# A change to a kernel

A Trainium2 kernel in raw Bass. Each change is traced through the code before it is run; then its result is given, and at the end why.

## The inputs

The reference program's inputs, by name, type and shape:

~~~text
L0_attn_hidden_states: float32 [4, 512, 512]
L0_attn_attention_mask: int32 [2, 1024]
L0_attn_ln_g: float32 [512]
L0_attn_ln_b: float32 [512]
L0_attn_Wq: float32 [512, 512]
L0_attn_bq: float32 [512]
L0_attn_Wqa: float32 [512, 512]
L0_attn_bqa: float32 [512]
L0_attn_Wk: float32 [512, 512]
L0_attn_bk: float32 [512]
L0_attn_Wka: float32 [512, 512]
L0_attn_bka: float32 [512]
L0_attn_Wv: float32 [512, 512]
L0_attn_bv: float32 [512]
L0_ffn_gate_w: int32 [2048, 512]
L0_ffn_gate_scale: float32 [2048]
L0_ffn_up_w: int32 [2048, 512]
L0_ffn_up_scale: float32 [2048]
L0_ffn_down_w: int32 [512, 2048]
L0_ffn_down_scale: float32 [512]
L1_attn_Wq: float32 [512, 2048]
L1_attn_Wk: float32 [512, 2048]
L1_attn_Wv: float32 [512, 2048]
L1_attn_Wz: float32 [512, 2048]
L1_attn_Wa: float32 [512, 16]
L1_attn_Wb: float32 [512, 16]
L1_attn_conv_q_w: float32 [2048, 4]
L1_attn_conv_k_w: float32 [2048, 4]
L1_attn_conv_v_w: float32 [2048, 4]
L1_attn_norm_w: float32 [2048]
L1_attn_Wout: float32 [2048, 512]
L1_ffn_Wg: float32 [8, 512, 512]
L1_ffn_Wu: float32 [8, 512, 512]
L1_ffn_Wd: float32 [8, 512, 512]
L1_ffn_Wr: float32 [512, 8]
L1_ffn_temperature: float32 [1]
~~~

## The kernel

This version passes the check below. Parts that the changes do not touch are left out, as marked.

~~~python
import math
from contextlib import ExitStack, contextmanager
import numpy as np
import concourse.bass as bass
from concourse import mybir
F32 = mybir.dt.float32
F32R = mybir.dt.float32r
I32 = mybir.dt.int32
ALU = mybir.AluOpType
ACT = mybir.ActivationFunctionType
AX = mybir.AxisListType
P = 128
BATCH, SEQ, HID = 4, 512, 512
TOK = BATCH * SEQ
KC = HID // P
NTT = TOK // P
TPB = SEQ // P
# ... lines 18 to 27 left out
def product(pe, out, left, right, first=True, last=True):
    n = len(left)
    for k in range(n):
# ... lines 31 to 33 left out
        done = pe.matmul(out, ll, rh, start=False, stop=last and k == n - 1)
# ... lines 35 to 44 left out
def wait_apart(eng, sem, value):
    eng.wait_ge(sem, value)
    if not isinstance(value, int):
        eng.nop(nofuse=True)
class Chain:
    def __init__(self, eng, sem, base=0, apart=False):
        self.eng, self.sem, self.n, self.base, self.apart = eng, sem, 0, base, apart
    def link(self, ins):
        ins.then_inc(self.sem, 1)
        self.n += 1
        (wait_apart if self.apart else type(self.eng).wait_ge)(self.eng, self.sem, self.base + self.n)
# ... lines 56 to 59 left out
class Norm(Part):
    def __init__(self, nc, ctx, name, mem, rows=None, banks=None, normalise=True, rms=None, store=None):
        sem = Sems(nc, name)
        self.mem, self.normalise, self.turn, self.rms, self.store = mem, normalise, banks is not None, rms, store
# ... lines 64 to 68 left out
        if rms:
# ... lines 70 to 72 left out
            self.s_root = sem("root")
            self.s_res = sem("res")
# ... lines 75 to 81 left out
        self.s_turn = sem("turn")
# ... lines 83 to 87 left out
    def load(self, sp, g):
        for t in range(TPB):
            sp.dma_start(self.res[t], self.saved[:, bass.ds((g * TPB + t) * HID, HID)]).then_inc(self.s_res, 16)
# ... lines 91 to 93 left out
    def sync(self, sp):
# ... lines 95 to 98 left out
        if self.store is not None:
# ... lines 100 to 104 left out
            sp.wait_ge(self.s_store, 16 * BATCH)
    def statistics(self, dve, g):
        if self.rms:
            wait_apart(dve, self.s_res, (g + 1) * (16 * TPB))
            for t in range(TPB):
                dve.scalar_tensor_tensor(self.row(g, t), self.row(g, t), self.ms[:, bass.ds(g * TPB + t, 1)],
                                         self.res[t], op0=ALU.mult, op1=ALU.add).then_inc(self.s_sum, 1)
# ... lines 112 to 118 left out
        dve.tensor_scalar(self.std[:, :], self.mv[:, :, 1], LN_EPS, None, ALU.add).then_inc(self.s_var, 1)
    def normalised(self, dve, g, t, out):
        return dve.tensor_scalar(out, self.row(g, t), self.mv[:, t, 0:1], self.rstd[:, t:t + 1],
                                 ALU.subtract, ALU.mult)
# ... lines 123 to 127 left out
    def vector(self, dve):
        dve.sem_inc(self.s_lo, TPB)
        if self.rms:
            dve.tensor_reduce(self.ms[:, :], self.ssum.rearrange("p (j h) -> p j h", h=HEADS), AX.X,
                              ALU.add).then_inc(self.s_ms, 1)
            dve.wait_ge(self.s_ms, 1)
            dve.tensor_scalar(self.ms[:, :], self.ms[:, :], 1.0 / (HEADS * HDIM), RMS_EPS,
                              ALU.mult, ALU.add).then_inc(self.s_ms, 1)
# ... lines 136 to 146 left out
        with dve.Fori(0, BATCH - 1) as g:
# ... lines 148 to 156 left out
        for t in range(TPB):
            remainder(BATCH - 1, t)
# ... lines 159 to 163 left out
    def root(self, pool, g):
        wait_apart(pool, self.s_var, g + 1)
        pool.tensor_tensor(self.rstd[:, :], self.std[:, :], self.mem["minus_half"][:, 0:TPB],
                           ALU.pow).then_inc(self.s_std, 1)
    def gpsimd(self, pool):
# ... lines 169 to 172 left out
        if self.normalise:
            with pool.Fori(0, BATCH) as g:
                self.root(pool, g)
    def scalar(self, act):
        if self.turn:
            with act.Fori(0, BATCH) as g:
# ... lines 179 to 184 left out
    def tensor(self, pe):
        if self.turn:
            with pe.Fori(0, BATCH) as g:
# ... lines 188 to 195 left out
def gated_units(nc, name, mem, w_gate, w_up, w_down, units, before, name_after, scales=None, expert_weight=None,
                store=None):
    x_tok, xT_hi, xT_lo = mem["x_tok"], mem["xT_hi"], mem["xT_lo"]
    quantised = scales is not None
    with phase(nc) as ctx:
        sem = Sems(nc, name)
        def sb(what, shape, dt=F32):
            return ctx.enter_context(nc.sbuf_tensor(f"{name}_{what}", shape, dt))
        def bank(what):
            return ctx.enter_context(nc.psum_tensor(f"{name}_{what}", [P, 512], F32))
# ... lines 206 to 220 left out
        G = [bank(f"G{r}") for r in range(2)]
        U = [bank(f"U{r}") for r in range(2)]
        D = [bank(f"D{r}") for r in range(TPB)]
# ... lines 224 to 232 left out
        s_hhi = sem("hhi")
        s_hlo = sem("hlo")
# ... lines 235 to 241 left out
        after = Norm(nc, ctx, name_after, mem, store=store)
        NB = 2
        CH = FPU * BATCH
        def rotated(eng, before, body):
            before()
            with eng.Fori(0, units // 2 - 1) as i:
                body(i, False)
            body(units // 2 - 1, True)
        def weight_split_hi(act, pair, u, p):
            for m in range(3):
                if quantised:
                    act.wait_ge(s_deq, u * 3 + (m + 1))
                elif m == 0:
                    act.wait_ge(s_raw[p], pair * 48 + 48)
                act.activation(w_hi[p][m][:, :], flat[p][m], ACT.Copy).then_inc(s_whi, 1)
        with nc.Block() as block:
            @block.sync
            def _(sp):
                if quantised:
                    for t, src in ((scale_gate, scales[0]), (scale_up, scales[1]), (scale_down, scales[2])):
                        sp.dma_start(t[:, :], src).then_inc(s_const, 16)
                def load(u, p):
                    for m, w in enumerate((w_gate, w_up, w_down)):
                        src = w[u, :, :] if isinstance(u, int) else w[bass.ds(u, 1), :, :].rearrange("a p n -> (a p) n")
                        sp.dma_start(raw[p][m][:, :], src).then_inc(s_raw[p], 16)
# ... lines 267 to 273 left out
                with sp.Fori(1, units // 2) as i:
# ... lines 275 to 279 left out
            def _(pe):
                for part in ahead:
                    part.tensor(pe)
                pe.sem_inc(s_ahead, 1)
                pe.sem_inc(s_d, 2 * TPB)
                def gate_up(u, t, p):
# ... lines 286 to 288 left out
                    for f in range(FPU):
# ... lines 290 to 292 left out
                        for m, (out, done) in enumerate(((G, s_g), (U, s_u))):
# ... lines 294 to 296 left out
                            product(pe, out[f][:, :], left, right).then_inc(done, 1)
                def down(u, t, p):
                    s = u * BATCH + t
                    pe.wait_ge(s_hlo, s * FPU + 2 + FPU)
                    for tt in range(TPB):
                        pe.wait_ge(s_acc, s * TPB + (tt + 1))
                        at = slice(tt * P, (tt + 1) * P)
                        left = [(in_hi[t % 2][:, f, at], in_lo[t % 2][:, f, at]) for f in range(FPU)]
# ... lines 305 to 307 left out
                def body(i, last):
                    steps = [(2 * i + p, t, p) for p in range(2) for t in range(BATCH)]
                    for n, step in enumerate(steps):
# ... lines 311 to 314 left out
                        down(*step)
                rotated(pe, lambda: gate_up(0, 0, 0), body)
            @block.scalar
            def _(act):
# ... lines 319 to 326 left out
                def step(u, t, p):
                    for f in range(FPU):
                        r = u * CH + (t * FPU + f)
                        act.wait_ge(s_g, r + 1)
                        wait_apart(act, s_h, r + 1)
                        if quantised:
                            sc = scale_gate[:, bass.ds(u * FPU + f, 1)]
                            act.activation(gated[f][:, :], G[f][:, :], ACT.Silu, scale=sc).then_inc(s_silu, 1)
                        else:
                            act.activation(gated[f][:, :], G[f][:, :], ACT.Silu).then_inc(s_silu, 1)
                        act.wait_ge(s_h, r + 3)
                        act.wait_ge(s_d, (u * BATCH + t) * TPB + TPB)
                        act.activation(in_hi[t % 2][:, f, :], inner[f][:, :], ACT.Copy).then_inc(s_hhi, 1)
                def body(i, last):
                    for p in range(2):
                        for t in range(BATCH):
                            step(2 * i + p, t, p)
                            if t == 1 and not (last and p):
                                act.wait_ge(s_d, (2 * i + p) * (BATCH * TPB) + 2 * TPB)
# ... lines 346 to 348 left out
            def _(pool):
                pool.sem_inc(s_hlo, 2)
# ... lines 351 to 358 left out
                def body(i, last):
                    for p in range(2):
                        for t in range(BATCH):
                            for f in range(FPU):
                                r = (2 * i + p) * CH + (t * FPU + f)
                                pool.wait_ge(s_hhi, r + 1)
                                pool.tensor_tensor(in_lo[t % 2][:, f, :], inner[f][:, :],
                                                   f32(in_hi[t % 2][:, f, :]), ALU.subtract).then_inc(s_hlo, 1)
                            if t == 1 and not (last and p):
                                weight_split_lo(2 * i + p + 1, 1 - p)
                            if last and p and t:
                                after.root(pool, t - 1)
                    if last:
                        after.root(pool, BATCH - 1)
                rotated(pool, lambda: None, body)
            @block.vector
            def _(dve):
                dve.sem_inc(s_h, NB)
                dve.sem_inc(s_acc, TPB)
                def dequantise(pair, p):
                    dve.wait_ge(s_raw[p], pair * 48 + 48)
# ... lines 380 to 382 left out
                    for f in range(FPU):
                        last = dve.scalar_tensor_tensor(flat[p][2][:, f * HID:(f + 1) * HID],
                                                        raw[p][2][:, f * HID:(f + 1) * HID], 128.0,
                                                        scale_down[:, :], op0=ALU.subtract, op1=ALU.mult)
                    last.then_inc(s_deq, 1)
                def inner_chunks(u, t, p):
                    for f in range(FPU):
# ... lines 390 to 392 left out
                        dve.wait_ge(s_hlo, r + 1)
                        if quantised:
                            ins = dve.scalar_tensor_tensor(inner[f][:, :], U[f][:, :],
                                                           scale_up[:, bass.ds(u * FPU + f, 1)], gated[f][:, :],
                                                           op0=ALU.mult, op1=ALU.mult)
                        else:
                            ins = dve.tensor_tensor(inner[f][:, :], U[f][:, :], gated[f][:, :], ALU.mult)
                        ins.then_inc(s_h, 1)
                def add(u, t, p, e):
                    for tt in range(TPB):
                        s = (u * BATCH + t) * TPB + tt
# ... lines 404 to 407 left out
                        if expert_weight is None:
                            ins = dve.tensor_tensor(row, D[tt][:, :], row, ALU.add)
                        else:
                            ins = dve.scalar_tensor_tensor(row, D[tt][:, :],
                                                           expert_weight[:, bass.ds(e + j * EXPERTS, 1)], row,
                                                           op0=ALU.mult, op1=ALU.add)
# ... lines 414 to 419 left out
                def rows_done(u, t):
                    dve.wait_ge(s_acc, (u * BATCH + t) * TPB + 2 * TPB)
                    after.rows_done(dve, t)
                def body(i, last):
                    steps = [(2 * i + p, t, p) for p in range(2) for t in range(BATCH)]
                    for n, (u, t, p) in enumerate(steps):
# ... lines 426 to 433 left out
                        add(u, t, p, i)
                    if last:
                        rows_done(u, BATCH - 1)
                rotated(dve, lambda: inner_chunks(0, 0, 0), body)
def until(eng, sem, value):
    if not isinstance(value, int) or value > 0:
        eng.wait_ge(sem, value)
def pooled_attention(nc, mem, x, w, biases):
    x_tok, ident = mem["x_tok"], mem["ident"]
    NAMES = ("q", "qa", "k", "ka", "v")
    SCALE = 1.0 / math.sqrt(HID)
    with phase(nc) as ctx:
        sem = Sems(nc, "pool")
        def sb(what, shape, dt=F32):
            return ctx.enter_context(nc.sbuf_tensor(f"pool_{what}", shape, dt))
        w_hi = {n: sb(f"w{n}_hi", [P, KC, HID], F32R) for n in NAMES}
        w_lo = {n: sb(f"w{n}_lo", [P, KC, HID], F32R) for n in NAMES}
        h_hi, h_lo = sb("h_hi", [P, KC, SEQ], F32R), sb("h_lo", [P, KC, SEQ], F32R)
        m_hi, m_lo = sb("m_hi", [P, KC, SEQ], F32R), sb("m_lo", [P, KC, SEQ], F32R)
        xn = sb("xn", [P, TPB, HID])
        hf = [sb(f"hf{j}", [P, SEQ]) for j in range(2)]
# ... lines 455 to 461 stand in the diff
        stats, mv = sb("stats", [P, TPB, 6]), sb("mv", [P, TPB, 2])
        var, rstd = sb("var", [P, TPB]), sb("rstd", [P, TPB])
        stats2, mv2 = sb("stats2", [P, TPB, 6]), sb("mv2", [P, TPB, 2])
        var2, rstd2 = sb("var2", [P, TPB]), sb("rstd2", [P, TPB])
        banks = [ctx.enter_context(nc.psum_tensor(f"pool_bank{j}", [P, SEQ], F32)) for j in range(4)]
        turned = [ctx.enter_context(nc.psum_tensor(f"pool_turned{j}", [P, TPB, P], F32)) for j in range(2)]
        back = [ctx.enter_context(nc.psum_tensor(f"pool_back{j}", [P, HID], F32)) for j in range(2)]
        G_, B_, BQ, BQA, BK, BKA, BV = (lambda k, n=n: col[:, n * KC + k:n * KC + k + 1] for n in range(7))
        staging = {"q": qf, "k": kf, "qa": mixed, "v": vf, "ka": res}
        ORDER = ("q", "k", "qa", "v", "ka")
# ... lines 472 to 478 left out
        s_ones = sem("ones")
        s_n1 = sem("n1")
        s_r1 = sem("r1")
        s_t = sem("t")
        s_hf = sem("hf")
        s_hhi, s_hlo = sem("hhi"), sem("hlo")
        s_mm = sem("mm")
# ... lines 486 to 511 stand in the diff
                view = x_tok[:, :].rearrange("p (j n) -> p j n", n=HID)
                def row(b):
                    sp.dma_start(view[:, b * TPB:(b + 1) * TPB, :],
                                 x[b, :, :].rearrange("(j p) n -> p j n", p=P)).then_inc(s_x, 16)
                    sp.wait_ge(s_x, (b + 1) * 16)
# ... lines 517 to 523 left out
                for b in range(1, BATCH):
                    row(b)
            @block.tensor
            def _(pe):
                def weights_ready(n):
                    at = ORDER.index(n)
                    pe.wait_ge(s_wlo_p if at % 2 else s_wlo_d, at // 2 + 1)
                def chunks(kind, b, rh, rl):
                    for m in range(KC):
                        at = place(kind, b, m)
                        until(pe, s_ev, at - 3)
                        product(pe, banks[m][:, :],
                                [(w_hi[kind][:, k, m * P:(m + 1) * P], w_lo[kind][:, k, m * P:(m + 1) * P])
                                 for k in range(KC)],
                                [(rh[:, k, :], rl[:, k, :]) for k in range(KC)]).then_inc(s_mm, 1)
                def turn(b):
                    pe.wait_ge(s_n1, b * N1 + N1)
                    for k in range(KC):
                        until(pe, s_hf, b * KC + (k - 1))
# ... lines 543 to 583 stand in the diff
                for n, c in ((0, 3), (1, 5)):
                    act.activation(scaled[:, n * KC:(n + 1) * KC], col[:, c * KC:(c + 1) * KC], ACT.Copy,
                                   scale=SCALE).then_inc(s_scaled, 1)
                act.wait_ge(s_scaled, 2)
                def split_hi(n):
                    act.wait_ge(s_raw[n], 16)
                    act.activation(w_hi[n][:, :, :], staging[n][:, :, :], ACT.Copy).then_inc(s_whi, 1)
                def bank(kind, b, m):
                    act.wait_ge(s_mm, place(kind, b, m) + 1)
                    return banks[m][:, :]
                def turn(b, first=False):
                    for k in range(KC):
                        act.wait_ge(s_t, b * KC + (k + 1))
                        until(act, s_hlo, b * KC + (k - 1))
                        act.activation(hf[k % 2][:, :], turned[k % 2][:, :, :].rearrange("p a b -> p (a b)"),
                                       ACT.Identity, bias=B_(k), scale=G_(k)).then_inc(s_hf, 1)
                        act.wait_ge(s_hf, b * KC + (k + 1))
# ... lines 601 to 652 stand in the diff
                def weight_lo(at):
                    n = ORDER[at]
                    pool.wait_ge(s_whi, at + 1)
                    pool.tensor_tensor(w_lo[n][:, :, :], staging[n][:, :, :], f32(w_hi[n][:, :, :]),
                                       ALU.subtract).then_inc(s_wlo_p, 1)
                def split_lo(hi_sem, lo_sem, hi, lo, src, b):
                    for m in range(KC):
                        pool.wait_ge(hi_sem, b * KC + (m + 1))
                        pool.tensor_tensor(lo[:, m, :], src(m), f32(hi[:, m, :]), ALU.subtract).then_inc(lo_sem, 1)
# ... lines 662 to 688 stand in the diff
                        x_tok[:, bass.ds(b * (TPB * HID) + t * HID, HID)]
                def weight_lo(at):
                    n = ORDER[at]
                    dve.wait_ge(s_whi, at + 1)
                    dve.tensor_tensor(w_lo[n][:, :, :], staging[n][:, :, :], f32(w_hi[n][:, :, :]),
                                      ALU.subtract).then_inc(s_wlo_d, 1)
                def first_norm(b, first=False):
                    wait_apart(dve, s_x, b * 16 + 16)
                    at = b * N1
                    for t in range(TPB):
                        dve.bn_stats(stats[:, t, :], row(b, t)).then_inc(s_n1, 1)
                    for t in range(TPB):
                        wait_apart(dve, s_n1, at + (t + 1))
                        dve.bn_aggr(mv[:, t, :], stats[:, t, :]).then_inc(s_n1, 1)
                    for t in range(TPB):
                        dve.wait_ge(s_n1, at + (TPB + t + 1))
                        dve.tensor_scalar(var[:, t:t + 1], mv[:, t, 1:2], LN_EPS, None, ALU.add).then_inc(s_n1, 1)
                    dve.wait_ge(s_r1, b + 1)
                    if not first:
                        dve.wait_ge(s_t, b * KC)
# ... lines 709 to 733 stand in the diff
                        dve.wait_ge(s_b, b * TPB + (t + 1))
                        dve.tensor_tensor(row(b, t), row(b, t), back[t % 2][:, :], ALU.add).then_inc(s_add, 1)
                        wait_apart(dve, s_add, b * TPB + (t + 3))
                        dve.bn_stats(stats2[:, t, :], row(b, t)).then_inc(s_n2, 1)
                    for t in range(TPB):
                        wait_apart(dve, s_n2, at + (t + 1))
                        dve.bn_aggr(mv2[:, t, :], stats2[:, t, :]).then_inc(s_n2, 1)
                    for t in range(TPB):
                        dve.wait_ge(s_n2, at + (TPB + t + 1))
                        dve.tensor_scalar(var2[:, t:t + 1], mv2[:, t, 1:2], LN_EPS, None, ALU.add).then_inc(s_n2, 1)
                    dve.wait_ge(s_r2, b + 1)
                    for t in range(TPB):
                        dve.tensor_scalar(row(b, t), row(b, t), mv2[:, t, 0:1], rstd2[:, t:t + 1],
                                          ALU.subtract, ALU.mult).then_inc(s_n2, 1)
                def prologue():
                    dve.memset(ones[:, :], 1.0).then_inc(s_ones, 1)
                    dve.wait_ge(s_ones, 1)
# ... lines 751 to 766 stand in the diff
        self.mem, self.w, self.n, self.n_tok = mem, w, n, n_tok
        self.by_token, self.by_feature = by_token, by_feature
        (self.w_hi, self.w_lo), (self.w_f, self.rows) = parts, plain
        self.prod, self.turned = banks
        self.s_w, self.s_hi, self.s_lo = sem("w"), sem("hi"), sem("lo")
        self.s_p = sem("p")
# ... lines 773 to 775 left out
        self.s_out = sem("out")
# ... lines 777 to 784 left out
    def sync(self, sp):
        if self.by_feature is not None:
            with sp.Fori(0, BATCH) as b:
                wait_apart(sp, self.s_r, b + 1)
                sp.dma_start(self.by_feature[:, bass.ds(b * SEQ, SEQ)], self.rows[0:self.n, :]).then_inc(self.s_out, 16)
            sp.wait_ge(self.s_out, 16 * BATCH)
    def vector(self, dve):
        n = self.n_tok
        with dve.Fori(0, BATCH) as b:
# ... lines 794 to 796 left out
        dve.wait_ge(self.s_c, BATCH)
        if self.by_feature is not None:
            dve.wait_ge(self.s_out, 16 * BATCH)
    def scalar(self, act):
        for b in range(BATCH):
            act.wait_ge(self.s_p, b + 1)
            if b:
                act.wait_ge(self.s_t, b)
                if self.by_feature is not None:
                    act.wait_ge(self.s_out, 16 * b)
            act.activation(self.rows, self.prod, ACT.Copy).then_inc(self.s_r, 1)
    def tensor(self, pe):
        xT_hi, xT_lo = self.mem["xT_hi"], self.mem["xT_lo"]
        pe.wait_ge(self.s_lo, 1)
        for b in range(BATCH):
# ... lines 812 to 823 left out
        pe.wait_ge(self.s_c, BATCH)
def lagged_attention(nc, mem, w_heads, w_out, conv, norm_w, tables, band, lag_a, lag_b, saved, before):
# ... lines 826 to 828 left out
    STEPS = HEADS * BATCH
    CONV = LAGS
    SPLIT_AT = {1: (0, 1), 2: (2, 3), 3: (4,)}
    with phase(nc) as ctx:
        sem = Sems(nc, "lag")
        def sb(what, shape, dt=F32):
            return ctx.enter_context(nc.sbuf_tensor(f"lag_{what}", shape, dt))
        def bank(what, shape=(P, SEQ)):
            return ctx.enter_context(nc.psum_tensor(f"lag_{what}", list(shape), F32))
# ... lines 838 to 860 left out
        ones = sb("ones", [P, 1])
        ssum = mem["ssum"]
        A, B = bank("A"), bank("B")
        scores = bank("scores", (P, TPB, 256))
        NORM_AT = 160
        VT, O = bank("VT"), bank("O")
        OP = [bank(f"OP{j}") for j in range(2)]
# ... lines 868 to 884 left out
        s_n2 = sem("n2")
        s_rn = sem("rn")
        s_b = sem("b")
        s_gate = sem("gate")
        s_p1 = sem("p1")
        s_p2 = sem("p2")
# ... lines 891 to 896 left out
        def slots(eng, task):
            def slot(i, c):
                steps = []
                for lag in range(4):
                    ok = not isinstance(i, int) or 0 <= 8 * i + c - lag < STEPS
                    steps.append(Step(i, c - lag) if ok else None)
                task(*steps)
            for c in range(3):
                slot(0, c)
            with eng.Fori(0, STEPS // 8 - 1) as i:
                for c in range(3, 11):
                    slot(i, c)
            for c in range(3, 11):
                slot(STEPS // 8 - 1, c)
        class Step:
            def __init__(self, i, c):
                if not isinstance(i, int):
                    self.s, self.head = i * 8 + c, i * 2 + c // BATCH
                else:
                    self.s, self.head = 8 * i + c, 2 * i + c // BATCH
                self.b, self.buf, self.wbuf = c % BATCH, c % 2, (c // BATCH) % 2
                self.known = isinstance(i, int)
            def past(self, eng, sem_, per=1, back=1):
                until(eng, sem_, (self.s - (back - 1)) * per)
            def past_apart(self, eng, sem_):
                self.past(eng, sem_)
                if not self.known:
                    eng.nop(nofuse=True)
            def now(self, eng, sem_, per=1, part=None):
                eng.wait_ge(sem_, self.s * per + (per if part is None else part))
        def next_head(st):
            return not st.known or st.head + 1 < HEADS
        def at(t, col):
            return t[:, bass.ds(col, 1)]
        with nc.Block() as block:
            @block.sync
            def _(sp):
                def load(head):
                    one = slice(head, head + 1) if isinstance(head, int) else bass.ds(head, 1)
# ... lines 936 to 941 left out
                for t, src in ((cos_sin[:, :, :].rearrange("p a n -> p (a n)"), tables), (band_t[:, :], band),
                               (conv_t[:, :], conv), (norm_t[:, :], norm_w)):
                    sp.dma_start(t, src).then_inc(s_const, 16)
# ... lines 945 to 947 left out
                def task(f, l1, l2, l3):
                    if f:
# ... lines 950 to 954 left out
                        src = lag_b[slice(row, row + 1) if isinstance(row, int) else bass.ds(row, 1),
                                    f.b * SEQ:(f.b + 1) * SEQ]
                        sp.dma_start(b_row[:, 0:SEQ], src.to_broadcast([P, SEQ])).then_inc(s_b, 16)
# ... lines 958 to 967 left out
            def _(pe):
                def projection(st, n, out, done):
                    cols = slice(st.b * SEQ, (st.b + 1) * SEQ)
                    product(pe, out[:, :],
                            [(w_hi[st.wbuf][:, n, k, :], w_lo[st.wbuf][:, n, k, :]) for k in range(KC)],
                            [(xT_hi[:, k, cols], xT_lo[:, k, cols]) for k in range(KC)]).then_inc(done, 1)
# ... lines 974 to 979 left out
                def task(f, l1, l2, l3):
# ... lines 981 to 988 left out
                    if l2:
                        l2.now(pe, s_p2)
# ... lines 991 to 1021 left out
                    if l1:
                        l1.now(pe, s_sqr, 2)
                        l1.past(pe, s_p1)
                        for n in range(2):
                            for t in range(TPB):
                                col = NORM_AT + n * TPB + t
                                pe.matmul(scores[:, 0, col:col + 1], squares[:, n, t * P:(t + 1) * P], ones[:, :],
# ... lines 1029 to 1047 left out
            def _(act):
                def split_hi(head, buf, mats):
                    act.wait_ge(s_raw, head * 32 + 32)
                    for n in mats:
                        if n < 4:
                            act.activation(w_hi[buf][:, n, :, :], raw[:, n, :, :], ACT.Copy).then_inc(s_whi, 1)
                        else:
                            act.activation(wo_hi[buf][:, :], raw_out[:, :], ACT.Copy).then_inc(s_whi, 1)
# ... lines 1056 to 1058 left out
                split_hi(0, 0, range(5))
# ... lines 1060 to 1062 left out
                def task(f, l1, l2, l3):
                    if f:
                        for n, (done, src, out) in enumerate(((s_q, A, s_sq), (s_k, B, s_sk))):
                            f.now(act, done)
                            f.past(act, s_cqk, 8, 2)
                            act.activation(act_in[n][f.buf][:, PAD:], src[:, :], ACT.Silu).then_inc(out, 1)
# ... lines 1069 to 1080 left out
                    if l1:
                        l1.now(act, s_b, 16)
                        l1.past_apart(act, s_p1)
                        for t in range(TPB):
                            tok = l1.b * TPB + t
                            last = act.activation(gate[:, t, :], b_row[:, t * P:t * P + BAND], ACT.Tanh,
                                                  scale=at(lag_a, l1.head + tok * HEADS))
                        last.then_inc(s_gate, 1)
                    if l2:
                        l2.now(act, s_otok)
                        l2.past_apart(act, s_ylo)
                        for t in range(TPB):
                            tok = l2.b * TPB + t
                            last = act.activation(y[:, t * P:(t + 1) * P], o_tok[:, t, :], ACT.Square,
                                                  accum_out=at(ssum, l2.head + tok * HEADS))
# ... lines 1096 to 1125 left out
            def _(pool):
                def split_lo(head, buf, mats):
                    for n in mats:
                        pool.wait_ge(s_whi, head * 5 + (n + 1))
                        if n < 4:
                            pool.tensor_tensor(w_lo[buf][:, n, :, :], raw[:, n, :, :], f32(w_hi[buf][:, n, :, :]),
                                               ALU.subtract).then_inc(s_wlo, 1)
                        else:
                            pool.tensor_tensor(wo_lo[buf][:, :], raw_out[:, :], f32(wo_hi[buf][:, :]),
                                               ALU.subtract).then_inc(s_wlo, 1)
# ... lines 1136 to 1139 left out
                def task(f, l1, l2, l3):
                    if f:
                        f.past(pool, s_s, 1, 2)
                        for n, (c, out) in enumerate(((cq, rot_q[f.buf][:, 0:SEQ]), (ck, rot_k[f.buf][:, :]))):
                            f.now(pool, s_cqk, 8, 7 + n)
                            pool.tensor_tensor(out, c[:, :], cos_sin[:, 0, :], ALU.mult).then_inc(s_cos, 1)
# ... lines 1146 to 1148 left out
                    if l1:
# ... lines 1150 to 1153 left out
                        pool.tensor_tensor(prob[:, :, :], prob[:, :, :],
                                           band_t[:, :].unsqueeze(1).to_broadcast([P, TPB, BAND]),
                                           ALU.mult).then_inc(s_p2, 1)
# ... lines 1157 to 1163 left out
            def _(dve):
                for part in ahead:
                    part.vector(dve)
                dve.sem_inc(s_acc, 2)
# ... lines 1168 to 1173 left out
                dve.memset(ones[:, :], 1.0).then_inc(s_init, 1)
                dve.tensor_scalar(lag_a, lag_a, 0.5, None, ALU.mult).then_inc(s_init, 1)
# ... lines 1176 to 1182 left out
                def task(f, l1, l2, l3):
# ... lines 1184 to 1202 left out
                    if l2:
                        l2.now(dve, s_ot)
                        l2.now(dve, s_sz)
                        dve.scalar_tensor_tensor(y[:, :], O[:, :], at(norm_t, l2.head), y[:, :],
                                                 op0=ALU.mult, op1=ALU.mult).then_inc(s_y, 1)
                    if l3:
                        for t in range(TPB):
# ... lines 1210 to 1212 left out
                            dve.tensor_tensor(row, OP[t % 2][:, :], row, ALU.add).then_inc(s_acc, 1)
                    if f:
                        for n, (rot, sw) in enumerate(((rot_q[f.buf][:, 0:SEQ], swapped[0]),
                                                       (rot_k[f.buf][:, :], swapped[1]))):
                            f.now(dve, s_swap[n], 32)
                            dve.tensor_tensor(sw[:, :], sw[:, :], cos_sin[:, 1, :], ALU.mult).then_inc(s_rot, 1)
                        for n, (rot, sw) in enumerate(((rot_q[f.buf][:, 0:SEQ], swapped[0]),
# ... lines 1220 to 1222 left out
                            dve.tensor_tensor(rot, rot, sw[:, :], ALU.add).then_inc(s_rot, 1)
                    if l1:
                        l1.now(dve, s_s)
                        l1.past(dve, s_rn)
                        dve.tensor_scalar(norm2[:, :], scores[:, 0, NORM_AT:NORM_AT + 2 * TPB], 1e-24, None,
                                          ALU.max).then_inc(s_n2, 1)
                        l1.now(dve, s_gate)
                        l1.past(dve, s_o)
                        dve.scalar_tensor_tensor(prob[:, :, :], gate[:, :, :], 1.0, scores[:, :, 0:BAND],
                                                 op0=ALU.add, op1=ALU.mult).then_inc(s_p1, 1)
# ... lines 1233 to 1235 left out
class Route(Part):
    CENTER, LOWER, UPPER = 1.0 / math.e, 0.5 - math.log(4.0 / 3.0), 0.5
    def __init__(self, nc, ctx, logits, temperature, number):
        sem = Sems(nc, "route")
# ... lines 1240 to 1244 left out
        self.key, self.picked, self.both, self.left = (tile(n) for n in ("key", "picked", "both", "left"))
        self.best, self.total, self.none, self.some = (small(n, [P, NTT]) for n in ("best", "total", "none", "some"))
        self.num, self.temp, self.inv_t = small("num", [P, EXPERTS]), small("temp", [P, 1]), small("inv_t", [P, 1])
        self.s_in, self.s_own, self.s_t = sem("in"), sem("own"), sem("t")
# ... lines 1249 to 1251 left out
    def early(self, sp):
        sp.dma_start(self.num, self.number).then_inc(self.s_in, 16)
        sp.dma_start(self.temp, self.temperature.rearrange("(a n) -> a n", a=1).to_broadcast([P, 1])).then_inc(self.s_in, 16)
# ... lines 1255 to 1262 left out
    def vector(self, dve):
        inh, dist, zone, wz, fb, out = self.inh, self.dist, self.zone, self.wz, self.fb, self.out
        key, picked, both, left = self.key, self.picked, self.both, self.left
# ... lines 1266 to 1269 left out
        dve.reciprocal(self.inv_t, self.temp).then_inc(self.s_t, 1)
        step = Chain(dve, self.s_own).link
# ... lines 1272 to 1274 left out
        step(dve.scalar_tensor_tensor(zone, inh, UPPER, zone, op0=ALU.is_le, op1=ALU.mult))
# ... lines 1276 to 1306 left out
def program(nc, a, out):
    lag_b = nc.dram_tensor("lag_b_scratch", [2 * HEADS, TOK], F32, kind="Internal").ap()
# ... lines 1309 to 1347 left out
def kernel(**inputs):
# ... lines 1349 to 1404 left out
    result = run_bass_kernel_spmd(nc, [host], core_ids=[0])
    return result.results[0]["out"].reshape(BATCH, SEQ, HID)
~~~

## The check

Each version is built for the chip and then run in the instruction-level simulator with its race detector on. The run must end, and the outputs must be finite and agree with the reference within bounds. A version can fail by a data race, a semaphore race, a deadlock, NaN or inf, wrong values, a read of memory that it has not written, or a refusal by the build. The simulator fills memory that was never written with NaN and refuses most reads of bytes that still belong to an earlier tile. The race detector takes semaphore waits and drains, with what follows from them, as order. Queue order serves between TensorE's matmuls and transposes, except in the row-tile case below; on another engine it does not order a compute instruction's write after an earlier compute instruction's read, whatever the distance. It also counts as data races, when nothing orders them, two engines on one PSUM bank and 32-partition quadrant, reads included; two matmuls from different row tiles of one tiling mode into one bank and quadrant; and two Pool instructions in which different Q7 cores both read or both write the same 16 partitions, the cores being counted from each operand's start partition. A wait on an engine's compute instruction covers its earlier compute instructions. Most reads of SBUF or PSUM bytes last written under another tensor's name are refused, padding included.

## Change 1, to the kernel above

~~~diff
--- before.py
+++ after.py
@@ -455,7 +455,6 @@
         qf, kf, vf = sb("qf", [P, KC, SEQ]), sb("kf", [P, KC, SEQ]), sb("vf", [P, KC, SEQ])
         mixed, res = sb("mixed", [P, KC, SEQ]), sb("res", [P, KC, SEQ])
         expw = [sb(f"expw{j}", [P, SEQ]) for j in range(KC)]
-        cum = sb("cum", [P, SEQ])
         ones = sb("ones", [P, 1])
         col = sb("col", [P, 7 * KC])
         scaled = sb("scaled", [P, 2 * KC])
@@ -486,26 +485,34 @@
         s_ev = sem("ev")
         s_qhi, s_qlo = sem("qhi"), sem("qlo")
         s_mhi, s_mlo = sem("mhi"), sem("mlo")
-        s_p1 = sem("p1")
-        s_p2 = sem("p2")
+        s_step = {k: sem(f"step_{k}") for k in ("qa", "ka")}
+        s_gain = {k: sem(f"gain_{k}") for k in ("qa", "ka")}
+        s_out = {k: sem(f"out_{k}") for k in ("qa", "ka")}
         s_b = sem("b")
         s_add = sem("add")
         s_n2 = sem("n2")
         s_r2 = sem("r2")
         N1 = 4 * TPB
         N2 = 4 * TPB
-        ROW = 6 * KC
+        ROW = 4 * KC
         FRONT, SLOT = 3 * KC, 5 * KC
         def place(kind, b, m):
-            if kind in ("v", "ka"):
-                return FRONT + b * SLOT + ("v", "ka").index(kind) * KC + m
-            n = ("q", "k", "qa").index(kind) * KC + m
-            return n if isinstance(b, int) and b == 0 else FRONT + (b - 1) * SLOT + 2 * KC + n
+            if isinstance(b, int) and b == 0 and kind in ("q", "k", "qa"):
+                return ("q", "k", "qa").index(kind) * KC + m
+            if isinstance(b, int) and b == BATCH - 1 and kind == "ka":
+                return FRONT + b * SLOT + KC + m
+            own = b if kind in ("v", "ka") else b - 1
+            return FRONT + own * SLOT + ("v", "q", "ka", "k", "qa").index(kind) * KC + m
+        def step(b, m, n):
+            return b * ROW + (m // 2 * 8 + n * 2 + m % 2)
         def in_slots(eng, prologue, slot):
             prologue()
-            with eng.Fori(0, BATCH - 1) as i:
+            slot(0, 1)
+            with eng.Fori(1, BATCH - 1) as i:
                 slot(i, i + 1)
             slot(BATCH - 1, None)
+        def later(b):
+            return not isinstance(b, int) or b > 0
         with nc.Block() as block:
             @block.sync
             def _(sp):
@@ -543,41 +550,44 @@
                         for t in range(TPB):
                             last = pe.transpose(turned[k % 2][:, t, :], xn[:, t, k * P:(k + 1) * P], ident[:, :])
                         last.then_inc(s_t, 1)
-                def queries_and_keys(b, first=False):
-                    if first:
-                        weights_ready("q")
+                def queries(b):
                     pe.wait_ge(s_hlo, b * KC + KC)
                     chunks("q", b, h_hi, h_lo)
-                    if first:
-                        weights_ready("k")
-                    chunks("k", b, h_hi, h_lo)
                 def query_weights(b):
                     pe.wait_ge(s_qlo, b * KC + KC)
                     chunks("qa", b, m_hi, m_lo)
                 def prologue():
                     turn(0)
-                    queries_and_keys(0, True)
+                    weights_ready("q")
+                    queries(0)
+                    weights_ready("k")
+                    chunks("k", 0, h_hi, h_lo)
                     weights_ready("qa")
                     query_weights(0)
                     weights_ready("v")
                     weights_ready("ka")
-                def slot(b, nxt):
-                    chunks("v", b, h_hi, h_lo)
-                    pe.wait_ge(s_mlo, b * KC + KC)
-                    chunks("ka", b, m_hi, m_lo)
-                    if nxt is not None:
-                        turn(nxt)
-                        queries_and_keys(nxt)
-                    pe.wait_ge(s_p2, b * ROW + (ROW + 1))
+                def turn_back(b):
+                    pe.wait_ge(s_out["ka"], b * KC + KC)
                     for t in range(TPB):
                         pe.wait_ge(s_add, b * TPB + (t + 1))
                         for m in range(KC):
                             last = pe.transpose(back[t % 2][:, m * P:(m + 1) * P], res[:, m, t * P:(t + 1) * P],
                                                 ident[:, :])
                         last.then_inc(s_b, 1)
+                def slot(b, nxt):
+                    chunks("v", b, h_hi, h_lo)
+                    if later(b):
+                        turn_back(b - 1)
                     if nxt is not None:
+                        turn(nxt)
+                        queries(nxt)
+                    pe.wait_ge(s_mlo, b * KC + KC)
+                    chunks("ka", b, m_hi, m_lo)
+                    if nxt is not None:
+                        chunks("k", nxt, h_hi, h_lo)
                         query_weights(nxt)
                 in_slots(pe, prologue, slot)
+                turn_back(BATCH - 1)
             @block.scalar
             def _(act):
                 act.wait_ge(s_col, 16)
@@ -601,52 +611,59 @@
                         if not first:
                             act.wait_ge(s_mm, place("v", b - 1, KC - 1) + 1)
                         act.activation(h_hi[:, k, :], hf[k % 2][:, :], ACT.Copy).then_inc(s_hhi, 1)
-                def queries_and_keys(b, first=False):
+                def queries(b):
                     for m in range(KC):
                         src = bank("q", b, m)
-                        if not first:
-                            act.wait_ge(s_p1, b * ROW)
+                        until(act, s_gain["qa"], b * KC)
                         act.activation(qf[:, m, :], src, ACT.Identity, bias=BQ(m)).then_inc(s_ev, 1)
+                def split_queries(b):
+                    for m in range(KC):
                         act.wait_ge(s_ev, place("q", b, m) + 1)
-                        if not first:
+                        if later(b):
                             act.wait_ge(s_mm, place("ka", b - 1, KC - 1) + 1)
                         act.activation(m_hi[:, m, :], qf[:, m, :], ACT.Copy).then_inc(s_qhi, 1)
-                    if first:
-                        split_hi("qa")
-                        split_hi("v")
+                def keys(b):
                     for m in range(KC):
-                        act.activation(kf[:, m, :], bank("k", b, m), ACT.Identity, bias=BK(m)).then_inc(s_ev, 1)
-                def exponentials(kind, b, column, free_sem, free_value):
+                        src = bank("k", b, m)
+                        until(act, s_out["qa"], b * KC)
+                        act.activation(kf[:, m, :], src, ACT.Identity, bias=BK(m)).then_inc(s_ev, 1)
+                def exponentials(kind, b, column, other, rows_of_other):
                     for m in range(KC):
                         src = bank(kind, b, m)
-                        if free_sem is not None:
-                            act.wait_ge(free_sem, free_value)
+                        if later(rows_of_other):
+                            act.wait_ge(s_out[other], (rows_of_other - 1) * KC + (m + 1))
                         act.activation(expw[m][:, :], src, ACT.Exp, bias=scaled[:, column + m:column + m + 1],
                                        scale=SCALE).then_inc(s_ev, 1)
                 def split_mixed(b):
                     for m in range(KC):
-                        act.wait_ge(s_p1, b * ROW + (m + 1) * 6)
+                        act.wait_ge(s_out["qa"], b * KC + (m + 1))
                         act.wait_ge(s_mm, place("qa", b, KC - 1) + 1)
                         act.activation(m_hi[:, m, :], mixed[:, m, :], ACT.Copy).then_inc(s_mhi, 1)
                 def prologue():
                     split_hi("q")
                     split_hi("k")
                     turn(0, True)
-                    queries_and_keys(0, True)
-                    exponentials("qa", 0, 0, None, 0)
+                    queries(0)
+                    split_queries(0)
+                    split_hi("qa")
+                    keys(0)
+                    split_hi("v")
                     split_hi("ka")
-                    split_mixed(0)
+                    exponentials("qa", 0, 0, "ka", 0)
                 def slot(b, nxt):
                     for m in range(KC):
                         src = bank("v", b, m)
-                        act.wait_ge(s_p2, b * ROW + 1)
+                        until(act, s_out["ka"], b * KC)
                         act.activation(vf[:, m, :], src, ACT.Identity, bias=BV(m)).then_inc(s_ev, 1)
-                    exponentials("ka", b, KC, s_p1, b * ROW + ROW)
                     if nxt is not None:
                         turn(nxt)
-                        queries_and_keys(nxt)
-                        exponentials("qa", nxt, 0, s_p2, b * ROW + (ROW + 1))
-                        split_mixed(nxt)
+                        queries(nxt)
+                    split_mixed(b)
+                    exponentials("ka", b, KC, "qa", b + 1)
+                    if nxt is not None:
+                        split_queries(nxt)
+                        keys(nxt)
+                        exponentials("qa", nxt, 0, "ka", nxt)
                 in_slots(act, prologue, slot)
             @block.gpsimd
             def _(pool):
@@ -662,27 +679,46 @@
                 def root(b, steps, n, src, out, done):
                     pool.wait_ge(steps, b * n + 3 * TPB)
                     pool.tensor_tensor(out[:, :], src[:, :], mem["minus_half"][:, 0:TPB], ALU.pow).then_inc(done, 1)
-                def front_lo(b):
+                def split_h(b):
                     split_lo(s_hhi, s_hlo, h_hi, h_lo, lambda m: hf[m % 2][:, :], b)
-                    split_lo(s_qhi, s_qlo, m_hi, m_lo, lambda m: qf[:, m, :], b)
+                def gain(kind, b, pair, by):
+                    for m in (2 * pair, 2 * pair + 1):
+                        pool.wait_ge(s_step[kind], step(b, m, 0) + 1)
+                        pool.tensor_tensor(expw[m][:, :], expw[m][:, :], by[:, m, :],
+                                           ALU.mult).then_inc(s_gain[kind], 1)
+                def result(kind, b, pair, by, out):
+                    for m in (2 * pair, 2 * pair + 1):
+                        pool.wait_ge(s_step[kind], step(b, m, 3) + 1)
+                        pool.tensor_tensor(out[:, m, :], expw[m][:, :], by[:, m, :], ALU.mult).then_inc(s_out[kind], 1)
                 def prologue():
                     root(0, s_n1, N1, var, rstd, s_r1)
-                    split_lo(s_hhi, s_hlo, h_hi, h_lo, lambda m: hf[m % 2][:, :], 0)
+                    split_h(0)
                     weight_lo(1)
                     split_lo(s_qhi, s_qlo, m_hi, m_lo, lambda m: qf[:, m, :], 0)
                     weight_lo(3)
-                    split_lo(s_mhi, s_mlo, m_hi, m_lo, lambda m: mixed[:, m, :], 0)
                 def slot(b, nxt):
                     if nxt is not None:
                         root(nxt, s_n1, N1, var, rstd, s_r1)
-                        front_lo(nxt)
-                    root(b, s_n2, N2, var2, rstd2, s_r2)
+                    gain("qa", b, 0, qf)
                     if nxt is not None:
-                        split_lo(s_mhi, s_mlo, m_hi, m_lo, lambda m: mixed[:, m, :], nxt)
+                        split_h(nxt)
+                    result("qa", b, 0, kf, mixed)
+                    gain("qa", b, 1, qf)
+                    result("qa", b, 1, kf, mixed)
+                    split_lo(s_mhi, s_mlo, m_hi, m_lo, lambda m: mixed[:, m, :], b)
+                    if later(b):
+                        root(b - 1, s_n2, N2, var2, rstd2, s_r2)
+                    gain("ka", b, 0, mixed)
+                    if nxt is not None:
+                        split_lo(s_qhi, s_qlo, m_hi, m_lo, lambda m: qf[:, m, :], nxt)
+                    until(pool, s_b, b * TPB)
+                    result("ka", b, 0, vf, res)
+                    gain("ka", b, 1, mixed)
+                    result("ka", b, 1, vf, res)
                 in_slots(pool, prologue, slot)
+                root(BATCH - 1, s_n2, N2, var2, rstd2, s_r2)
             @block.vector
             def _(dve):
-                dve.sem_inc(s_p2, 1)
                 dve.sem_inc(s_add, 2)
                 def row(b, t):
                     return x_tok[:, (b * TPB + t) * HID:(b * TPB + t + 1) * HID] if isinstance(b, int) else \
@@ -709,25 +745,26 @@
                     for t in range(TPB):
                         dve.tensor_scalar(xn[:, t, :], row(b, t), mv[:, t, 0:1], rstd[:, t:t + 1],
                                           ALU.subtract, ALU.mult).then_inc(s_n1, 1)
-                def pooling(kind, b, m, sem_, at, gain, by, out):
-                    chain = Chain(dve, sem_, at)
-                    dve.wait_ge(s_ev, place(kind, b, m) + 1)
-                    e = expw[m]
-                    chain.link(dve.tensor_tensor_scan(cum[:, :], ones[:, :].to_broadcast([P, SEQ]), e[:, :], 0.0, ALU.mult, ALU.add))
-                    chain.link(dve.reciprocal(cum[:, :], cum[:, :]))
-                    chain.link(dve.tensor_tensor(e[:, :], e[:, :], cum[:, :], ALU.mult))
-                    chain.link(dve.tensor_tensor(e[:, :], e[:, :], gain, ALU.mult))
-                    chain.link(dve.tensor_tensor_scan(cum[:, :], ones[:, :].to_broadcast([P, SEQ]), e[:, :], 0.0, ALU.mult, ALU.add))
-                    chain.link(dve.tensor_tensor(out, cum[:, :], by, ALU.mult))
-                def first_pooling(b, first=False):
-                    if not first:
-                        dve.wait_ge(s_mlo, b * KC)
-                    for m in range(KC):
-                        pooling("qa", b, m, s_p1, b * ROW + 6 * m, qf[:, m, :], kf[:, m, :], mixed[:, m, :])
-                def second_pooling(b):
-                    dve.wait_ge(s_add, b * TPB + 2)
-                    for m in range(KC):
-                        pooling("ka", b, m, s_p2, b * ROW + (6 * m + 1), mixed[:, m, :], vf[:, m, :], res[:, m, :])
+                def pooling(kind, b, out):
+                    every = ones[:, :].to_broadcast([P, SEQ])
+                    done = s_step[kind]
+                    def own(m, n):
+                        dve.wait_ge(done, step(b, m, n) + 1)
+                    for pair in range(KC // 2):
+                        both = [(m, expw[m][:, :], out[:, m, :]) for m in (2 * pair, 2 * pair + 1)]
+                        for m, e, c in both:
+                            dve.wait_ge(s_ev, place(kind, b, m) + 1)
+                            dve.tensor_tensor_scan(c, every, e, 0.0, ALU.mult, ALU.add).then_inc(done, 1)
+                        for m, e, c in both:
+                            own(m, 0)
+                            dve.reciprocal(c, c).then_inc(done, 1)
+                        for m, e, c in both:
+                            own(m, 1)
+                            dve.wait_ge(s_gain[kind], b * KC + (m + 1))
+                            dve.tensor_tensor(c, e, c, ALU.mult).then_inc(done, 1)
+                        for m, e, c in both:
+                            own(m, 2)
+                            dve.tensor_tensor_scan(e, every, c, 0.0, ALU.mult, ALU.add).then_inc(done, 1)
                 def second_norm(b):
                     at = b * N2
                     for t in range(TPB):
@@ -751,16 +788,16 @@
                     weight_lo(0)
                     first_norm(0, True)
                     weight_lo(2)
-                    first_pooling(0, True)
                     weight_lo(4)
                 def slot(b, nxt):
                     if nxt is not None:
                         first_norm(nxt)
-                    second_pooling(b)
-                    second_norm(b)
-                    if nxt is not None:
-                        first_pooling(nxt)
+                    pooling("qa", b, mixed)
+                    if later(b):
+                        second_norm(b - 1)
+                    pooling("ka", b, res)
                 in_slots(dve, prologue, slot)
+                second_norm(BATCH - 1)
 class Projection(Part):
     def __init__(self, nc, ctx, name, mem, w, n, by_token, n_tok, parts, plain, banks, by_feature=None):
         sem = Sems(nc, name)
~~~

### Trace

1. The hunks, in order.
 - `cum` (SBUF [P, SEQ]) is dropped.
 - `s_p1`/`s_p2` become `s_step`, `s_gain`, `s_out`, each for "qa" and "ka". `ROW` becomes 16, `place` is renumbered, `step` and `later` are added, and slot 0 is peeled out of the loop.
 - PE: order becomes v, `turn_back(b - 1)`, turn, q, ka, k, qa; it touches `banks`, `turned`, `back`, `res`.
 - ACT: queries, split, keys and exponentials are separated, with new waits; it touches qf, kf, vf, expw, m_hi.
 - Pool: `gain` and `result` products are added, and the splits and roots move.
 - DVE: pooling works in pairs, with the running sum in `mixed` or `res`; `second_norm` lags one batch; `sem_inc(s_p2, 1)` goes.

2. Numbering of `place`, with KC=4, FRONT=12, SLOT=20. Batch 0: q 0-3, k 4-7, qa 8-11. Slot 0: v 12-15, q(1) 16-19, ka(0) 20-23, k(1) 24-27, qa(1) 28-31. Slot 3: v 72-75, ka 76-79 through the integer branch. PE issues in that order, and ACT evicts v, q, ka, k, qa in the same order, so `until(pe, s_ev, at - 3)` names the previous eviction of bank m. The numbering agrees.

3. Numbering of `step`: b*16 + pair*8 + n*2 + m%2. DVE issues for each pair four stages of two, so batch 0 has pair 0 at 0-7 and pair 1 at 8-15. `gain` waits for stage 0 and `result` for stage 3, each plus one. Only DVE increments `s_step`, so each value has one meaning.

4. Does pooling race between Pool and DVE? The scan reads e and writes c. `gain` rewrites e only after `step(b, m, 0) + 1`, while the reciprocal touches only c. Stage 2 waits `own(m, 1)` and `s_gain` at `b * KC + (m + 1)`. Stage 3 writes e after `own(m, 2)`, when both readers have finished. `result` writes c after stage 3 has read it. Every pair of accesses is ordered.

5. First use of `mixed`, `res`, `vf` as staging. `weight_lo(2)` on DVE reads `mixed`; the first scan into it waits for the qa exponential, which follows PE's `weights_ready("qa")`, which follows that subtract. `res` and `vf` are covered likewise by `weights_ready("ka")` and `weights_ready("v")` before `slot(0, 1)`. The staging bytes are released in time.

6. Reuse of expw, qf, kf, m_hi. Exponentials ka(b) wait `s_out["qa"]` at b*4+m+1, and qa(nxt) waits `s_out["ka"]` at b*4+m+1. Queries wait all gains of the earlier batch, and keys wait all its results. `split_mixed` waits the qa product; `split_queries` waits the ka product. Each new write into these buffers has its earlier readers behind a wait.

7. Does the prologue run through? ACT splits q and k, turns, evicts q, then splits qa; DVE's `weight_lo(2)` waits `s_whi` 3, which that split provides. Pool does `weight_lo(1)` before the q split, so PE gets k and then qa. Nothing is circular there.

8. Slot 0 (b=0, nxt=1). DVE does `first_norm(1)`; Pool does `root(1)`, gain pair 0, then `split_h(1)`. That split needs `s_hhi` from ACT `turn(1)`, hence `s_t` from PE `turn(1)`. PE reaches it straight after v, since `later(0)` is false. Pool goes on to pair 1, split of mixed, gain ka pair 0. Its q split needs `split_queries(1)`, after exponentials ka(0), whose inputs PE makes once `s_mlo` is 4. Slot 0 completes.

9. Slot 1 (b=1, nxt=2), the first loop trip. PE runs v(1), then `turn_back(0)`, before `turn(2)`. `turn_back(0)` waits `s_out["ka"]` >= 4, met at the end of Pool's slot 0. Then `pe.wait_ge(s_add, b * TPB + (t + 1))` asks 1, 2, 3, 4 for t = 0 to 3. `dve.sem_inc(s_add, 2)` provides 2, so t=0 and t=1 pass and each raises `s_b`. For t=2 the value 3 requires the first add of `second_norm(0)`. Where does DVE issue that add?

10. DVE's slot 1 is `first_norm(2)`, `pooling("qa", 1, mixed)`, then `second_norm(0)`. `first_norm(2)` gets its root from Pool's first action and `s_t` >= 8 from slot 0, so it finishes. Pooling pair 0 can finish, as Pool's `gain("qa", 1, 0, qf)` precedes `split_h`. Pooling pair 1, stage 2, waits `s_gain["qa"]` >= 1*4+3 = 7.

11. Who raises `s_gain["qa"]` to 7? Pool's slot 1 issues `root(2)`, `gain("qa", b, 0, qf)` (count 6), `split_h(nxt)`, `result("qa", b, 0, kf, mixed)`, and only then `gain("qa", b, 1, qf)`. `split_h(2)` waits `s_hhi` >= 2*4+1 = 9. ACT raises that in `turn(2)`, behind `act.wait_ge(s_t, b * KC + (k + 1))`, also 9. PE raises `s_t` to 9 in `turn(2)`, which stands after `turn_back(0)` in its queue.

12. The circle closes: PE at `s_add` >= 3, with 2 present, waits for DVE's `second_norm(0)`; DVE in pooling pair 1 waits for `s_gain` 7; Pool in `split_h(2)` waits for `s_hhi` 9; ACT waits for `s_t` 9; PE has to pass `s_add` first. Is there another increment of `s_add`? The printed lines have the initial 2 and the add in `second_norm`, whose own `wait_apart(dve, s_add, b * TPB + (t + 3))` agrees with an offset of 2 and one increment per add. Could a queue run ahead? The Trainium skill's PSUM page states strict FIFO for the ScalarE, VectorE and GpSimdE queues, and matmuls in program order on TensorE. No schedule avoids the stall.

13. Remaining places. Two semaphores become six, SBUF use falls by `cum`, and the new Pool operands are all SBUF tensors, so no PSUM access arises. The new DVE operands start at partition 0. The scan keeps its former form with a different output. No earlier refusal or race appears in the lines printed.

14. Weighing: the data ordering holds wherever followed, while the four-engine wait cycle in slot 1 is certain on every schedule. The run should stop in the first loop trip, with PE halted halfway through `turn_back(0)`.

Verdict before the run: it deadlocks (chance of passing: 3 in 100).

### Result

The version deadlocked.

~~~text
DeadlockException: Deadlock detected!
simulate(): machine quiescent with 23 timeline(s) still parked — deadlock:
  core 0 I-1291: parked on SemWait { wait: SyncWait { sync_type: semaphore, id: 115, ant_name: Some("pool_t"), wait_mode: sem_ge_reg, wait_value: None, wait_reg: Some("Activation_tmp_1287") }, receive_overhead_ns: 4 }
  core 0 I-1587: parked on SemWait { wait: SyncWait { sync_type: semaphore, id: 117, ant_name: Some("pool_hhi"), wait_mode: sem_ge_reg, wait_value: None, wait_reg: Some("Pool_tmp_1584") }, receive_overhead_ns: 35 }
  core 0 I-2013: parked on SemWait { wait: SyncWait { sync_type: semaphore, id: 127, ant_name: Some("pool_gain_qa"), wait_mode: sem_ge_reg, wait_value: None, wait_reg: Some("DVE_tmp_2010") }, receive_overhead_ns: 7 }
  core 0 I-2336: parked on SemWait { wait: SyncWait { sync_type: semaphore, id: 97, ant_name: Some("barrier_Pool_Activation_PE_DVE_SP_release"), wait_mode: sem_ge_imm, wait_value: Some(1), wait_reg: None }, receive_overhead_ns: 0 }
  core 0 I-642: parked on SemWait { wait: SyncWait { sync_type: semaphore, id: 132, ant_name: Some("pool_add"), wait_mode: sem_ge_reg, wait_value: None, wait_reg: Some("PE_tmp_639") }, receive_overhead_ns: 29 }
[cut]
~~~

## Trying a fix

Steps 9 to 12 found it: in the cut message PE parks on `pool_add`, ACT on `pool_t`, Pool on `pool_hhi`, DVE on `pool_gain_qa`. PE must issue `turn(nxt)` before `turn_back(b - 1)`. Moving only that call keeps every numbering, and it still precedes ka(b), which guards `res`.

~~~diff
--- before.py
+++ after.py
@@ -577,9 +577,9 @@
                 def slot(b, nxt):
                     chunks("v", b, h_hi, h_lo)
-                    if later(b):
-                        turn_back(b - 1)
                     if nxt is not None:
                         turn(nxt)
                         queries(nxt)
+                    if later(b):
+                        turn_back(b - 1)
                     pe.wait_ge(s_mlo, b * KC + KC)
                     chunks("ka", b, m_hi, m_lo)
~~~

PE now feeds `split_h(nxt)`, so Pool reaches the second gain pair and DVE reaches `second_norm(b - 1)` while PE waits in `turn_back`. The q products need only the v evictions, already released by `s_out["ka"]`. The scan into `res` still follows ka(b), hence the transposes. What remains is a race or refusal in later trips that the stall hid; the recounted waits show none, so passing is likely. Chance of passing: 88 in 100.

The patched version passed the check.

The pass confirms that the four queues get through every trip; the patched version was not run on a chip. The patch cures the fault and gives up only the earlier place of `turn_back(b - 1)`. "PE must issue" is too strong: `gain("qa", b, 1, qf)` ahead of `split_h(nxt)` on Pool would open the circle too, untested. "Need only the v evictions" is false: `queries` first has `pe.wait_ge(s_hlo, b * KC + KC)`.

## Why change 1 failed

The deciding rule is queue order: each engine issues in program order and passes a wait only once the value is there. Before the change, PE's slot issued `turn(nxt)` and `queries_and_keys(nxt)` ahead of the transposes into `back`, so `turn(nxt)`, which the other queues need for the next batch, did not stand behind that slot's waits on `s_add`; only `query_weights(nxt)` did.

A chip would hang too (not run): the Trainium skill's page on debugging hangs lists an unsatisfiable set of semaphore waits as a cause.

The trace in hindsight. The verdict before the run was right. Steps 11 and 12 decided it. Four of the semaphore names in the message, `pool_add`, `pool_t`, `pool_hhi` and `pool_gain_qa`, are the four links the trace named. PE parked on `pool_add` shows that no other increment of `s_add` let it through; the message does not print the values waited for. Recounted: `place` gives 72 to 79 in slot 3, `step` 0 to 15 in batch 0, and the wait values of steps 6 and 9 hold. Steps 3 to 6 on data order are tested by the stopped run only as far as it got; the patched version's pass supports them in the simulator only.

To carry over. When work with a wait is put at a new place in one engine's queue, list what it waits for and follow each producer through the other queues: none may depend on something the first engine issues only after that wait.
